# A change to a kernel

A Trainium2 kernel in raw Bass. Each change is traced through the code before it is run; then its result is given, and at the end why.

## The inputs

From the reference program:

~~~python
kernel_name = 'mk_decoder_postln_d2_seqx_r8_df1e29'
~~~

The reference program's inputs, by name, type and shape:

~~~text
x: float32 [1, 1024, 128]
ctx_1024: float32 [1, 6404, 128]
mask_BxS2_ik0: int32 [1, 6404]
L0_attn_W_qkv: float32 [384, 128]
L0_attn_W_out: float32 [128, 128]
L0_xattn_Wq: float32 [128, 128]
L0_xattn_bq: float32 [128]
L0_xattn_Wk: float32 [128, 128]
L0_xattn_bk: float32 [128]
L0_xattn_Wv: float32 [128, 128]
L0_xattn_bv: float32 [128]
L0_xattn_Wo: float32 [128, 128]
L0_xattn_bo: float32 [128]
L0_ffn_Wqkv: float32 [6, 128, 3072]
L0_ffn_q_scale: float32 [6, 64]
L0_ffn_k_scale: float32 [6, 64]
L0_ffn_Wo: float32 [6, 1024, 128]
L0_ffn_ln_g: float32 [6, 128]
L0_ffn_ln_b: float32 [6, 128]
L0_ffn_W1: float32 [6, 128, 682]
L0_ffn_b1: float32 [6, 682]
L0_ffn_W2: float32 [6, 341, 128]
L0_ffn_b2: float32 [6, 128]
L1_attn_qkv_w: float32 [384, 128]
L1_attn_q_norm_w: float32 [8]
L1_attn_q_norm_b: float32 [8]
L1_attn_k_norm_w: float32 [8]
L1_attn_k_norm_b: float32 [8]
L1_attn_proj_w: float32 [128, 128]
L1_attn_proj_b: float32 [128]
L1_xattn_Wq: float32 [128, 1024]
L1_xattn_Wk: float32 [128, 1024]
L1_xattn_Wv: float32 [128, 1024]
L1_xattn_Wo: float32 [1024, 128]
L1_xattn_bo: float32 [128]
L1_ffn_w_gate: float32 [384, 128]
L1_ffn_w_up: float32 [384, 128]
L1_ffn_w_down: float32 [128, 384]
~~~

## The kernel

This version passes the check below. Parts that the changes do not touch are left out, as marked.

~~~python
from contextlib import ExitStack
import numpy as np
import concourse.bass as bass
from concourse import mybir
F32 = mybir.dt.float32
F32R = mybir.dt.float32r
BF16 = mybir.dt.bfloat16
ALU = mybir.AluOpType
ACT = mybir.ActivationFunctionType
AX = mybir.AxisListType
P = 128
T = 1024
D = 128
NTOK = T // P
BANK = 512
EPS = 1e-5
MASKED = -1e30
KEYS = 6404
SMALL_HEADS = 16
SMALL_DIM = D // SMALL_HEADS
GROUP = 64
WIN = 32
LDIM = 64
LHEADS = 16
LINNER = LHEADS * LDIM
LPAIRS = LHEADS // 2
SPAN = P + WIN
HID = int(D * 4 * 2 / 3)
HCH = [(0, 128), (128, 128), (256, HID - 256)]
QDIM = 384
QBLOCK = 32
# ... lines 32 to 37 stand in the diff
        self.sems = []
        ctx.callback(self.clear_semaphores)
    def clear_semaphores(self):
        if self.sems:
            self.nc.clear_and_free_semaphores(self.sems)
            self.nc.all_engine_barrier()
    def sb(self, name, shape, dt=F32):
        return self.ctx.enter_context(self.nc.sbuf_tensor(f"{self.tag}_{name}", shape, dt))
    def ps(self, name, shape, dt=F32):
        return self.ctx.enter_context(self.nc.psum_tensor(f"{self.tag}_{name}", shape, dt))
    def sem(self, name):
        self.sems.append(self.nc.alloc_semaphore(f"{self.tag}_{name}"))
        return self.sems[-1]
class Norm:
    def __init__(self, s, name, z, out, ones, eps, psum, ready, ready_per, work=None):
        self.z, self.out, self.ones, self.eps, self.psum = z, out, ones, eps, psum
        self.ready, self.ready_per = ready, ready_per
        self.dev, self.sq = work or (s.sb(f"{name}_dev", [P, T]), s.sb(f"{name}_sq", [P, T]))
# ... lines 56 to 60 left out
        self.inv_done = s.sem(f"{name}_inv_done")
        self.gain_done = s.sem(f"{name}_gain_done")
        self.done = s.sem(f"{name}_done")
    def tensor(self, pe, i=None, c=1):
        pe.wait_ge(self.ready, at(i, self.ready_per, c))
        for h in range(2):
            last = pe.matmul(self.psum[:, h * BANK:(h + 1) * BANK], self.ones[:],
                             self.z[:, h * BANK:(h + 1) * BANK], start=True, stop=True)
        last.then_inc(self.mean_done, 1)
        pe.wait_ge(self.sq_done, at(i, 1, 1))
        for h in range(2):
            last = pe.matmul(self.psum[:, h * BANK:(h + 1) * BANK], self.ones[:],
                             self.sq[:, h * BANK:(h + 1) * BANK], start=True, stop=True)
        last.then_inc(self.var_done, 1)
    def vector(self, dve, i=None, gain=None, shift=None):
        dve.wait_ge(self.mean_done, at(i, 1, 1))
        dve.tensor_tensor(self.dev[:], self.z[:], self.psum[:], ALU.subtract).then_inc(self.dev_done, 1)
        dve.wait_ge(self.std_done, at(i, 1, 1))
        dve.reciprocal(self.sq[:], self.sq[:]).then_inc(self.inv_done, 1)
        dve.wait_ge(self.inv_done, at(i, 1, 1))
        if gain is None:
            dve.tensor_tensor(self.out[:], self.dev[:], self.sq[:], ALU.mult).then_inc(self.done, 1)
        else:
# ... lines 84 to 86 left out
            dve.tensor_scalar(self.out[:], self.dev[:], shift, None, ALU.add).then_inc(self.done, 1)
    def scalar(self, act, i=None):
        act.wait_ge(self.dev_done, at(i, 1, 1))
        act.activation(self.sq[:], self.dev[:], ACT.Square).then_inc(self.sq_done, 1)
        act.wait_ge(self.var_done, at(i, 1, 1))
        act.activation(self.sq[:], self.psum[:], ACT.Sqrt, bias=self.eps[:, 0:1]).then_inc(self.std_done, 1)
def load_stage(nc, A, g):
    with ExitStack() as ctx:
        s = Scope(nc, ctx, "load")
        loaded = s.sem("loaded")
        block = ctx.enter_context(nc.Block())
        @block.sync
        def _(sp):
            sp.dma_start(g.xT[:], A["xT"]).then_inc(loaded, 16)
            sp.dma_start(g.ident[:], A["ident"]).then_inc(loaded, 16)
            sp.wait_ge(loaded, 32)
        @block.vector
        def _(dve):
            dve.memset(g.mean_mat[:], 1.0 / D)
            dve.memset(g.eps[:], EPS)
def linear_attention_stage(nc, A, g):
    BUCKET = 64
    NB = T // BUCKET
    with ExitStack() as ctx:
# ... lines 111 to 120 left out
        sums = s.sb("sums", [P, NB, D + 1])
# ... lines 122 to 149 left out
        norm = Norm(s, "ln", z, g.xT, g.mean_mat, g.eps, norm_ps, z_done, 0)
        block = ctx.enter_context(nc.Block())
        heads = lambda ap: ap.rearrange("p (h e) -> p h e", e=SMALL_DIM)
        @block.sync
        def _(sp):
            sp.dma_start(w_qkv[:], A["W_qkvT"]).then_inc(loaded, 16)
            sp.dma_start(w_out[:], A["W_outT"]).then_inc(loaded, 16)
            sp.dma_start(same_head[:], A["same_head"]).then_inc(loaded, 16)
        @block.tensor
        def _(pe):
# ... lines 160 to 171 left out
            for n in range(NB):
                if n >= 2:
                    pe.wait_ge(sums_done, n - 1)
                lo = BUCKET * (n % 2)
# ... lines 176 to 257 left out
class Wide:
    def __init__(self, tag, keys, groups, heads, scale, q_src, k_src, v_src, biased, masked, ctx):
        self.tag, self.keys, self.groups, self.heads, self.scale = tag, keys, groups, heads, scale
        self.q_src, self.k_src, self.v_src = q_src, k_src, v_src
        self.biased, self.masked, self.ctx = biased, masked, ctx
def wide_attention_stage(nc, A, g, cfg):
    N, G, H = cfg.keys, cfg.groups, cfg.heads
    chunks = [(c, min(BANK, N - c)) for c in range(0, N, BANK)]
    wides = [(c, min(2 * BANK, N - c)) for c in range(0, N, 2 * BANK)]
    tiles = [(c, min(P, N - c)) for c in range(0, N, P)]
    vgroups = [tiles[c:c + 8] for c in range(0, len(tiles), 8)]
    NT, NCH, NW = len(tiles), len(chunks), len(wides)
    RING = NCH + len(vgroups)
    WCOLS = 2 * P + GROUP
    with ExitStack() as ctx:
        s = Scope(nc, ctx, cfg.tag)
        w = s.sb("w", [P, WCOLS + 2 + (GROUP if cfg.biased else 0)])
        w_o = s.sb("w_o", [P, P])
        bias_o = s.sb("bias_o", [P, 1])
        k_hl = s.sb("k_hl", [P, N], F32R)
        k_h1 = s.sb("k_h1", [P, N], F32R)
        v_h1 = s.sb("v_h1", [P, NT, P], F32R)
        v_l0 = s.sb("v_l0", [P, NT, P], F32R)
        q_hh = s.sb("q_hh", [P, T], F32R)
        q_lm = s.sb("q_lm", [P, T], F32R)
        p_full = s.sb("p_full", [P, 2, T])
        p_hi = s.sb("p_hi", [P, 2, T], F32R)
        p_lo = s.sb("p_lo", [P, 2, T], F32R)
        peaks = s.sb("peaks", [P, NTOK, NW])
        peak = s.sb("peak", [P, NTOK])
        inv = s.sb("inv", [GROUP, T])
# ... lines 289 to 302 left out
        acc = s.ps("acc", [P, T])
        aux = s.ps("aux", [P, T])
        pair = lambda j: score[:, 2 * (j % 2):2 * (j % 2) + 2, :]
        consts = s.sem("consts")
        ready = s.sem("ready")
        pool_set = s.sem("pool_set")
        w_loaded = s.sem("w_loaded")
# ... lines 310 to 314 left out
        hi_done = s.sem("hi_done")
# ... lines 316 to 323 left out
        s_ps = s.sem("s_ps")
        exp_done = s.sem("exp_done")
        lo_done = s.sem("lo_done")
        pv_done = s.sem("pv_done")
        inv_done = s.sem("inv_done")
        o_link = s.sem("o_link")
        o_done = s.sem("o_done")
        y_ps = s.sem("y_ps")
        y_sum = s.sem("y_sum")
        o_clear = s.sem("o_clear")
        norm = Norm(s, "ln", y, g.xT, g.mean_mat, g.eps, aux, y_sum, 0,
                    work=(p_full[:, 0, :], p_full[:, 1, :]))
        if cfg.ctx:
            ctxT = s.sb("ctxT", [P, N])
            ctx_loaded = s.sem("ctx_loaded")
            cfg.k_src = cfg.v_src = ctxT
        block = ctx.enter_context(nc.Block())
# ... lines 341 to 496 left out
        def _(pool):
            cells = ((k_h1[GROUP:P, :], 0.0), (v_l0[:, :, GROUP:P], 0.0), (v_h1[:, :, GROUP:P], 1.0),
                     (q_lm[GROUP:P, :], 0.0), (w_o[GROUP:P, :], 0.0), (k_h1[GROUP:GROUP + 1, :], 1.0))
            for n, (ap, value) in enumerate(cells):
                if n:
                    pool.wait_ge(pool_set, n)
                pool.memset(ap.bitcast(F32), value).then_inc(pool_set, 1)
            pool.wait_ge(pool_set, len(cells))
            pool.sem_inc(ready, 1)
# ... lines 506 to 603 left out
def masked_attention_stage(nc, A, g):
    NCH = A["mask_rows"].shape[0]
    G, H = D // GROUP, GROUP // SMALL_DIM
    HEADS = G * H
    NT = BANK // P
    TILES = HEADS * NT
    SCALE = SMALL_DIM ** -0.5
    with ExitStack() as outer:
        s = Scope(nc, outer, "msk")
        w = s.sb("w", [P, G, 2 * P + GROUP + 2 + GROUP])
        w_o = s.sb("w_o", [P, G, D])
        bias_o = s.sb("bias_o", [P, 1])
# ... lines 616 to 618 left out
        q_lm = s.sb("q_lm", [P, G, T], F32R)
        q_head = s.sb("q_head", [P, 2, T], F32R)
        top = s.sb("top", [P, NTOK, HEADS])
# ... lines 622 to 624 left out
        cols = lambda h: slice(h * BANK, (h + 1) * BANK)
# ... lines 626 to 629 left out
            consts = s.sb("consts", [NCH, 2 * NCH + 2])
# ... lines 631 to 641 left out
            def _(sp):
                for to, src in ((mask[:], A["mask_rows"]), (consts[:], A["chunk_consts"]),
                                (w[:], A["L0_xattn_w"].rearrange("o p n -> p o n")),
                                (w_o[0:GROUP], A["L0_xattn_wo"].rearrange("o p n -> p o n")),
                                (bias_o[:], A["L0_xattn_bo"]), (head_rows[:], A["head_rows"]),
                                (peak_rows[:], A["peak_rows"])):
                    sp.dma_start(to, src).then_inc(loaded, 16)
# ... lines 649 to 662 left out
            def _(act):
                for n in range(G):
                    act.wait_ge(q_done, n + 1)
                    act.activation(q_hi[:, n, :], q_ps[:, n, :], ACT.Identity, bias=w[:, n, BK - 1:BK])\
                       .then_inc(hi_done, 1)
            @block.gpsimd
            def _(pool):
                pool.memset(q_lm[GROUP:P, :, :].bitcast(F32), 0.0)
                pool.memset(w_o[GROUP:P, :, :], 0.0)
# ... lines 672 to 698 left out
        with ExitStack() as ctx:
            s = Scope(nc, ctx, "mx")
            keys = s.sb("keys", [P, BANK])
            k_hl = s.sb("k_hl", [P, G, BANK], F32R)
# ... lines 703 to 705 left out
            part = s.sb("part", [P, 2, NTOK])
            k_ps = s.ps("k_ps", [P, G, BANK])
            sc = s.ps("sc", [P, 2, 2, BANK])
# ... lines 709 to 713 left out
            def _(sp):
                with sp.Fori(0, count(sp)) as a:
                    c, start = chunk(sp, a)
                    sp.wait_ge(S["lo_done"], a * (G + 1) + 1)
                    sp.dma_start(keys[:], A["ctxT"][:, bass.ds(start, BANK)]).then_inc(S["loaded"], 16)
                    sp.dma_start(m_int[:], A["mask_rows"][bass.ds(c, 1), :]).then_inc(S["loaded"], 16)
# ... lines 720 to 741 left out
            def _(act):
                with act.Fori(0, count(act)) as a:
                    for n in range(G):
                        act.wait_ge(S["k_done"], a * G + (n + 1))
                        act.activation(k_hl[:, n, :], k_ps[:, n, :], ACT.Identity, bias=w[:, n, BK:BK + 1])\
                           .then_inc(S["hi_done"], 1)
# ... lines 748 to 750 left out
                dve.sem_inc(S["lo_done"], 1)
# ... lines 752 to 780 left out
        with ExitStack() as ctx:
            s = Scope(nc, ctx, "pv")
            keys = s.sb("keys", [P, BANK])
            k_hl = s.sb("k_hl", [P, G, BANK], F32R)
            k_h1 = s.sb("k_h1", [P, G, BANK], F32R)
            v_full = s.sb("v_full", [P, G, NT, GROUP])
            v_h1 = s.sb("v_h1", [P, G, NT, P], F32R)
            v_l0 = s.sb("v_l0", [P, G, NT, P], F32R)
# ... lines 789 to 791 left out
            p_full = s.sb("p_full", [P, 2, T])
            p_hi = s.sb("p_hi", [P, 2, T], F32R)
            p_lo = s.sb("p_lo", [P, 2, T], F32R)
            sums = s.sb("sums", [P, G, T])
            o = s.sb("o", [P, G, T])
            y = s.sb("y", [P, T])
            sc = s.ps("sc", [P, 4, BANK])
            acc = s.ps("acc", [P, 2, T])
# ... lines 800 to 803 left out
            norm = Norm(s, "ln", y, g.xT, g.mean_mat, g.eps, sc[:, 0:2, :].rearrange("p a b -> p (a b)"),
# ... lines 805 to 807 left out
            def _(sp):
                with sp.Fori(0, count(sp)) as a:
                    c, start = chunk(sp, a)
                    sp.wait_ge(S["proj_done"], a * (2 * G) + 1)
                    sp.dma_start(keys[:], A["ctxT"][:, bass.ds(start, BANK)]).then_inc(S["loaded"], 16)
                    sp.dma_start(m_int[:], A["mask_cols"][:, bass.ds(c * NT, NT)]).then_inc(S["loaded"], 16)
            @block.tensor
            def _(pe):
# ... lines 816 to 822 left out
                with pe.Fori(0, count(pe)) as a:
# ... lines 824 to 829 left out
                    for n in range(G):
                        for j in range(NT):
                            last = pe.matmul(sc[:, G + n, j * GROUP:(j + 1) * GROUP], keys[:, j * P:(j + 1) * P],
                                             w[:, n, 2 * P:2 * P + GROUP], start=True, stop=True,
                                             skip_group_check=True)
                        last.then_inc(S["proj_ps"], 1)
                    pe.wait_ge(S["proj_done"], a * (2 * G) + (2 * G + 1))
                    for x in range(TILES + 1):
                        hd, j = x // NT, x % NT
                        if x < TILES:
# ... lines 840 to 843 left out
                            key = slice(j * P, (j + 1) * P)
# ... lines 845 to 850 left out
                        if x >= 1:
# ... lines 852 to 856 left out
                            for h in range(2):
                                to = acc[:, hd % 2, cols(h)]
# ... lines 859 to 873 left out
            def _(act):
# ... lines 875 to 878 left out
                act.sem_inc(S["exp_done"], 1)
                with act.Fori(0, count(act)) as a:
                    for n in range(G):
                        act.wait_ge(S["proj_ps"], a * (2 * G) + (n + 1))
                        act.activation(k_hl[:, n, :], sc[:, n, :], ACT.Identity, bias=w[:, n, BK:BK + 1])\
                           .then_inc(S["hi_done"], 1)
                    for n in range(G):
                        act.wait_ge(S["vf_done"], a * G + (n + 1))
                        act.activation(v_h1[:, n, :, 0:GROUP], v_full[:, n, :, :], ACT.Identity)\
                           .then_inc(S["hi_done"], 1)
                    for x in range(TILES):
                        act.wait_ge(S["s_ps"], a * TILES + (x + 1))
                        if x >= 2:
                            act.wait_ge(S["pv_done"], a * TILES + (x - 1))
                        src = sc[:, 2 * (x % 2):2 * (x % 2) + 2, :]
# ... lines 894 to 896 left out
                        last.then_inc(S["exp_done"], 1)
                norm.scalar(act)
            @block.gpsimd
            def _(pool):
                cells = ((k_h1[GROUP:P], 0.0), (v_l0[:, :, :, GROUP:P], 0.0), (v_h1[:, :, :, GROUP:P], 1.0),
                         (k_h1[GROUP:GROUP + H], 1.0))
                for n, (ap, value) in enumerate(cells):
                    if n:
                        pool.wait_ge(S["pool_set"], n)
                    pool.memset(ap.bitcast(F32), value).then_inc(S["pool_set"], 1)
                pool.wait_ge(S["pool_set"], len(cells))
                pool.sem_inc(S["set_up"], 1)
            @block.vector
            def _(dve):
                dve.memset(sums[:], 0.0)
                dve.memset(o[:], 0.0).then_inc(S["set_up"], 1)
                dve.wait_ge(S["set_up"], 2)
                dve.wait_ge(S["top_row"], G)
                dve.sem_inc(S["proj_done"], 1)
                dve.sem_inc(S["acc_free"], 1)
                with dve.Fori(0, count(dve)) as a:
                    dve.wait_ge(S["loaded"], a * 32 + 32)
                    dve.tensor_scalar(m_key[:], m_int[:], 0.0, -3e38, ALU.is_equal, ALU.mult)
                    def head_queries(hd):
                        if hd >= 2:
                            dve.wait_ge(S["s_ps"], a * TILES + NT * (hd - 1))
# ... lines 923 to 926 left out
                    for n in range(G):
                        dve.wait_ge(S["hi_done"], a * (2 * G) + (n + 1))
                        dve.tensor_copy(k_h1[0:GROUP, n, :], k_hl[0:GROUP, n, :])
                        dve.scalar_tensor_tensor(out=k_hl[GROUP:P, n, :], in0=sc[GROUP:P, n, :],
                                                 scalar=w[GROUP:P, n, BK:BK + 1], in1=k_hl[GROUP:P, n, :],
                                                 op0=ALU.add, op1=ALU.subtract).then_inc(S["proj_done"], 1)
                    for n in range(G):
                        dve.wait_ge(S["proj_ps"], a * (2 * G) + (G + n + 1))
                        dve.tensor_tensor(v_full[:, n, :, :],
                                          sc[:, G + n, 0:NT * GROUP].rearrange("p (t e) -> p t e", e=GROUP),
                                          w[:, n, BV:BV + GROUP].unsqueeze(1).to_broadcast([P, NT, GROUP]), ALU.add)\
                           .then_inc(S["vf_done"], 1)
                    head_queries(0)
                    for n in range(G):
                        dve.wait_ge(S["hi_done"], a * (2 * G) + (G + n + 1))
                        dve.tensor_tensor(v_l0[:, n, :, 0:GROUP], v_full[:, n, :, :], v_h1[:, n, :, 0:GROUP],
                                          ALU.subtract).then_inc(S["proj_done"], 1)
                    def evacuate(hd):
                        dve.wait_ge(S["pv_done"], a * TILES + NT * (hd + 1))
                        dve.wait_ge(S["acc_free"], a * HEADS + (hd + 1))
                        dve.scalar_tensor_tensor(out=sums[:, hd // H, :], in0=acc[:, hd % 2, :],
                                                 scalar=head_rows[:, hd % H:hd % H + 1], in1=sums[:, hd // H, :],
                                                 op0=ALU.mult, op1=ALU.add).then_inc(S["acc_free"], 1)
                    for hd in range(HEADS):
                        if hd + 1 < HEADS:
                            head_queries(hd + 1)
                        for j in range(NT):
                            x = hd * NT + j
                            dve.wait_ge(S["exp_done"], a * TILES + (x + 2))
                            if x >= 2:
                                dve.wait_ge(S["pv_done"], a * TILES + (x - 1))
                            dve.tensor_tensor(p_lo[:, x % 2, :], p_full[:, x % 2, :], p_hi[:, x % 2, :],
                                              ALU.subtract).then_inc(S["lo_done"], 1)
# ... lines 960 to 963 left out
                inv = (y[0:GROUP, :], p_full[0:GROUP, 0, :])
                for n in range(G):
                    last = dve.reciprocal(inv[n], sums[GROUP:P, n, :])
                last.then_inc(S["inv_done"], 1)
                dve.wait_ge(S["inv_done"], 1)
                for n in range(G):
                    last = dve.tensor_tensor(o[0:GROUP, n, :], sums[0:GROUP, n, :],
                                             inv[n], ALU.mult)
                last.then_inc(S["o_done"], 1)
                dve.wait_ge(S["o_done"], 1)
                dve.wait_ge(S["y_ps"], 1)
# ... lines 975 to 980 stand in the diff
        s = Scope(nc, ctx, "pre")
        w_qk = s.sb("w_qk", [P, 2 * D])
        gain = s.sb("gain", [P, 2 * D])
        shift = s.sb("shift", [P, 2 * D])
        qk = s.sb("qk", [P, NTOK, 2 * D])
        sq = s.sb("sq", [P, NTOK, 2 * D])
        mean = s.sb("mean", [P, NTOK * HD])
        std = s.sb("std", [P, NTOK * HD])
        kmean = s.sb("kmean", [P, 1])
        qk_ps = s.ps("qk_ps", [P, 4, BANK])
        tr_ps = s.ps("tr_ps", [P, 2 * T])
# ... lines 992 to 1000 left out
        block = ctx.enter_context(nc.Block())
        heads = lambda ap: ap.rearrange("p t (h e) -> p (t h) e", e=SMALL_DIM)
        spread = lambda ap: ap.unsqueeze(2).to_broadcast([P, NTOK * HD, SMALL_DIM])
        @block.sync
        def _(sp):
            sp.dma_start(w_qk[:], A["L1_w_qkT"]).then_inc(loaded, 16)
            sp.dma_start(gain[:], A["L1_gain"]).then_inc(loaded, 16)
            sp.dma_start(shift[:], A["L1_shift"]).then_inc(loaded, 16)
        @block.tensor
        def _(pe):
            pe.wait_ge(loaded, 48)
            for t in range(NTOK):
                pe.matmul(qk_ps[:, t // 2, (t % 2) * 2 * D:(t % 2 + 1) * 2 * D], g.xT[:, t * P:(t + 1) * P],
                          w_qk[:], start=True, stop=True, skip_group_check=True).then_inc(qk_done, 1)
            pe.wait_ge(normed, 1)
            for a in range(2):
                for t in range(NTOK):
                    last = pe.transpose(tr_ps[:, a * T + t * P:a * T + (t + 1) * P], qk[:, t, a * D:(a + 1) * D],
                                        g.ident[:])
                last.then_inc(tr_done, 1)
        @block.scalar
        def _(act):
            act.wait_ge(dev_done, 1)
            act.activation(sq[:], qk[:], ACT.Square).then_inc(sq_done, 1)
            act.wait_ge(var_done, 1)
            act.activation(std[:], std[:], ACT.Sqrt, bias=g.eps[:, 0:1], scale=1.0 / SMALL_DIM).then_inc(std_done, 1)
        @block.vector
        def _(dve):
# ... lines 1029 to 1034 left out
            src = qk_ps[:].rearrange("p a (b h e) -> p (a b h) e", b=2, e=SMALL_DIM)
            linked(dve.tensor_reduce(mean[:], src, AX.X, ALU.add))
            linked(dve.tensor_scalar(mean[:], mean[:], 1.0 / SMALL_DIM, None, ALU.mult))
            dve.tensor_tensor(heads(qk[:]), src, spread(mean[:]), ALU.subtract).then_inc(dev_done, 1)
            dve.wait_ge(sq_done, 1)
            dve.tensor_reduce(std[:], heads(sq[:]), AX.X, ALU.add).then_inc(var_done, 1)
# ... lines 1041 to 1053 left out
def local_stage(nc, A, g):
    L = A["L0_ffn_w"].shape[0]
    with ExitStack() as ctx:
        s = Scope(nc, ctx, "loc")
        w_qkv = s.sb("w_qkv", [P, 3 * LINNER])
        w_o = s.sb("w_o", [P, LPAIRS, D])
# ... lines 1060 to 1088 left out
        sc = s.ps("sc", [P, 2, BANK])
# ... lines 1090 to 1093 left out
        S = {n: s.sem(n) for n in names}
        norm_in = s.sem("norm_in")
        norm = Norm(s, "ln", xs[:, WIN:WIN + T], xn, g.mean_mat, g.eps, sc[:].rearrange("p a b -> p (a b)"),
# ... lines 1097 to 1103 left out
        block = ctx.enter_context(nc.Block())
        @block.sync
        def _(sp):
            sp.dma_start(rope[:], A["rope"]).then_inc(S["consts"], 16)
            sp.dma_start(band[:], A["band"]).then_inc(S["consts"], 16)
            with sp.Fori(0, L) as i:
                sp.wait_ge(S["w_free"], i)
                for to, name, view in ((w_qkv, "L0_ffn_w", "o p n -> (o p) n"), (w_1, "L0_ffn_w1", "o p n -> (o p) n"),
                                       (w_o, "L0_ffn_wo", "o p c n -> (o p) c n"),
                                       (w_2, "L0_ffn_w2", "o p c n -> (o p) c n"),
                                       (vec, "L0_ffn_vec", "o p n -> (o p) n"),
                                       (scales, "L0_ffn_scales", "o p c n -> (o p) c n")):
                    src = A[name][bass.ds(i, 1)]
                    sp.dma_start(to[:], src.rearrange(view)).then_inc(S["w_loaded"], 16)
        NDMA = 6
        def items():
# ... lines 1120 to 1207 left out
        def _(act):
            act.wait_ge(S["setup"], 4)
            with act.Fori(0, L) as i:
                for t in range(NTOK):
# ... lines 1212 to 1233 left out
                    for b in range(2):
                        x = TR * t + 2 + b
                        act.wait_ge(S["tr_ps"], i * (TR * NTOK) + (x + 1))
                        for odd in range(2):
                            rows = slice(64 * odd, 64 * odd + 64)
                            keys = tr[rows, x % 2, :].rearrange("p (c q) -> p c q", q=P)
# ... lines 1240 to 1376 left out
def quantised_stage(nc, A, g):
    NQ = QDIM // P
    with ExitStack() as ctx:
# ... lines 1380 to 1385 left out
        up = s.sb("up", [P, NQ, T])
        gate = s.sb("gate", [P, NQ, T])
        sig = s.sb("sig", [P, NQ, T])
        part = s.sb("part", [P, 2])
        top = s.sb("top", [P, 1])
        step = s.sb("step", [P, 2])
# ... lines 1392 to 1396 left out
        S = {n: s.sem(n) for n in names}
        norm = Norm(s, "ln", z, x, g.mean_mat, g.eps, big[:, 0, :], S["z_done"], 0)
        block = ctx.enter_context(nc.Block())
        @block.sync
        def _(sp):
            for n, name in enumerate(("q_gate", "q_up", "q_down")):
                sp.dma_start(raw[:, n * QDIM:(n + 1) * QDIM], A[name]).then_inc(S["loaded"], 16)
            sp.wait_ge(norm.done, 1)
            sp.dma_start(A["outT"], x[:]).then_inc(S["stored"], 16)
            sp.wait_ge(S["stored"], 16)
# ... lines 1407 to 1433 left out
        def _(act):
            for n in range(3):
                act.wait_ge(S["tr_ps"], n + 1)
                act.activation(wT[:, n * NQ:(n + 1) * NQ, :],
                               tr[:, 0:NQ * P].rearrange("p (c o) -> p c o", o=P), ACT.Copy).then_inc(S["wT_done"], 1)
            act.wait_ge(S["sig_in"], 1)
            act.activation(sig[:], gate[:], ACT.Sigmoid).then_inc(S["sig_done"], 1)
            norm.scalar(act)
        @block.gpsimd
        def _(pool):
            for n in range(5):
                pool.wait_ge(S["top_in"], n + 1)
                pool.partition_all_reduce(top[:], part[:, 0:1], P, bass.bass_isa.ReduceOp.max)\
                    .then_inc(S["top_done"], 1)
        @block.vector
        def _(dve):
# ... lines 1450 to 1460 left out
            def act_qdq(src, dst, axis):
# ... lines 1462 to 1465 left out
                dve.tensor_tensor(part[:, 0:1], part[:, 0:1], part[:, 1:2], ALU.max).then_inc(S["top_in"], 1)
                dve.wait_ge(S["top_done"], n_top[0])
# ... lines 1468 to 1484 left out
            dve.memset(part[:, 1:2], 0.0).then_inc(S["x_done"], 1)
            dve.wait_ge(S["up_ps"], 1)
            linked(dve.tensor_copy(up[:], big[:]))
            dve.memset(part[:, 1:2], 0.0).then_inc(S["up_read"], 1)
# ... lines 1489 to 1491 left out
            act_qdq(gate[:], gate[:], AX.XY)
            dve.memset(part[:, 1:2], 0.0).then_inc(S["sig_in"], 1)
# ... lines 1494 to 1497 left out
            act_qdq(gate[:], gate[:], AX.XY)
            linked(dve.tensor_tensor(gate[:], gate[:], up[:], ALU.mult))
            act_qdq(gate[:], gate[:], AX.XY)
            dve.memset(part[:, 1:2], 0.0).then_inc(S["o_done"], 1)
            dve.wait_ge(S["y_ps"], 1)
            dve.tensor_tensor(z[:], g.xT[:], tr[:], ALU.add).then_inc(S["z_done"], 1)
            norm.vector(dve)
class Globals:
    pass
def decoder(nc, A, stages):
    with ExitStack() as ctx:
        g = Globals()
        s = Scope(nc, ctx, "all")
        g.xT = s.sb("xT", [P, T])
        g.ident = s.sb("ident", [P, P])
        g.mean_mat = s.sb("mean_mat", [P, P])
        g.eps = s.sb("eps", [P, 1])
        keys = KEYS
# ... lines 1516 to 1520 left out
        if "C" in stages:
            local_stage(nc, A, g)
        if "D" in stages:
            with ExitStack() as inner:
                s = Scope(nc, inner, "mid")
                g.qnT = s.sb("qnT", [P, T])
                g.knT = s.sb("knT", [P, T])
                small_heads_prologue(nc, A, g)
# ... lines 1529 to 1536 stand in the diff
            with ExitStack() as inner:
                s = Scope(nc, inner, "dump")
                stored = s.sem("stored")
                block = inner.enter_context(nc.Block())
                @block.sync
                def _(sp):
                    sp.dma_start(A["outT"], g.xT[:]).then_inc(stored, 16)
                    sp.wait_ge(stored, 16)
def layouts(x):
    x = {k: np.asarray(v) for k, v in x.items()}
    a = {}
    a["xT"] = x["x"][0].T
    keys = x["mask_BxS2_ik0"].shape[1]
    padded = -(-keys // BANK) * BANK
    a["ctxT"] = np.zeros((D, padded), np.float32)
    a["ctxT"][:, :keys] = x["ctx_1024"][0].T
    mask = np.zeros(padded, np.int32)
    mask[:keys] = x["mask_BxS2_ik0"][0]
# ... lines 1555 to 1559 left out
    a["ident"] = np.eye(P, dtype=np.float32)
# ... lines 1561 to 1567 left out
    def groups(n, wq, wk, wv, wo, extra=()):
        cols = lambda w, i: w[:, i * GROUP:(i + 1) * GROUP]
        packed = [np.concatenate([cols(wq, i), cols(wq, i), cols(wk, i), cols(wk, i), cols(wv, i)]
                                 + [e(i) for e in extra], axis=1) for i in range(n)]
        return np.stack(packed), wo.reshape(n, GROUP, D)
# ... lines 1573 to 1575 left out
    a["L0_xattn_w"], a["L0_xattn_wo"] = groups(
        2, x["L0_xattn_Wq"], x["L0_xattn_Wk"], x["L0_xattn_Wv"], x["L0_xattn_Wo"],
        (lambda i: twice(bq, i), lambda i: twice(bk, i), lambda i: np.tile(bv[i * GROUP:(i + 1) * GROUP], (P, 1))))
    a["L0_xattn_bo"] = col(x["L0_xattn_bo"])
    zero2 = (lambda i: np.zeros((P, 2), np.float32),)
    eye = np.eye(D, dtype=np.float32)
    qkv = x["L1_attn_qkv_w"].T
    a["L1_attn_w"], a["L1_attn_wo"] = groups(2, eye, eye, qkv[:, 2 * D:], x["L1_attn_proj_w"].T, zero2)
    a["L1_attn_bo"] = col(x["L1_attn_proj_b"])
# ... lines 1585 to 1592 stand in the diff
    t = np.arange(T, dtype=np.float32)
    freqs = (t[:, None] * inv_freq[None, :]).astype(np.float32)
    freqs = np.concatenate([freqs, freqs], -1)
    base = ((half + np.float32(0.4 * LDIM)) / np.float32(1.4 * LDIM)).astype(np.float32)
    power = ((t - T // 2) / (WIN // 2)).astype(np.float32)
    scale = (base[None, :] ** power[:, None]).astype(np.float32)
    scale = np.concatenate([scale, scale], -1)
    sign = np.where(np.arange(LDIM) < LDIM // 2, np.float32(-1), np.float32(1))
    cos, sin = np.cos(freqs), np.sin(freqs) * sign
    inv = np.float32(1.0) / scale
    tables = np.stack([cos * scale, sin * scale, cos * inv, sin * inv]).astype(np.float32)
    a["rope"] = tables.reshape(4, NTOK, P, LDIM).transpose(2, 0, 1, 3)
# ... lines 1605 to 1614 left out
    for n, (lo, m) in enumerate(HCH):
        w2[:, 0:m, n, :] = x["L0_ffn_W2"][:, lo:lo + m, :]
        vec[:, 0:m, n] = x["L0_ffn_b1"][:, lo:lo + m]
        vec[:, 0:m, 3 + n] = x["L0_ffn_b1"][:, HID + lo:HID + lo + m]
    for n, name in enumerate(("ln_g", "ln_b", "b2")):
# ... lines 1620 to 1629 left out
    return {k: np.ascontiguousarray(v) for k, v in a.items()}
def kernel(**inputs):
# ... lines 1632 to 1635 left out
    A = {k: nc.dram_tensor(f"in_{k}", v.shape, mybir.dt.from_np(v.dtype), kind="ExternalInput").ap()
         for k, v in arrays.items()}
    A["outT"] = nc.dram_tensor("outT", (D, T), F32, kind="ExternalOutput").ap()
# ... lines 1639 to 1641 left out
~~~

## The check

Each version is built for the chip and then run in the instruction-level simulator with its race detector on. The run must end, and the outputs must be finite and agree with the reference within bounds. A version can fail by a data race, a semaphore race, a deadlock, NaN or inf, wrong values, a read of memory that it has not written, or a refusal by the build. The simulator fills memory that was never written with NaN and refuses most reads of bytes that still belong to an earlier tile. The race detector takes semaphore waits and drains, with what follows from them, as order. Queue order serves between TensorE's matmuls and transposes, except in the row-tile case below; on another engine it does not order a compute instruction's write after an earlier compute instruction's read, whatever the distance. It also counts as data races, when nothing orders them, two engines on one PSUM bank and 32-partition quadrant, reads included; two matmuls from different row tiles of one tiling mode into one bank and quadrant; and two Pool instructions in which different Q7 cores both read or both write the same 16 partitions, the cores being counted from each operand's start partition. A wait on an engine's compute instruction covers its earlier compute instructions. Most reads of SBUF or PSUM bytes last written under another tensor's name are refused, padding included.

## Change 1, to the kernel above

~~~diff
--- before.py
+++ after.py
@@ -32,6 +32,14 @@
 ROUND = 1.5 * 2.0 ** 23
 def at(i, per, c):
     return c if i is None else i * per + c
+def runs(tiles):
+    out = []
+    for n, (_, size) in enumerate(tiles):
+        if out and out[-1][0] == size:
+            out[-1] = (size, out[-1][1], n + 1)
+        else:
+            out.append((size, n, n + 1))
+    return out
 class Scope:
     def __init__(self, nc, ctx, tag):
         self.nc, self.ctx, self.tag = nc, ctx, tag
@@ -975,6 +983,325 @@
                 dve.scalar_tensor_tensor(out=y[:], in0=acc[:, 0, :], scalar=bias_o[:, 0:1], in1=g.xT[:],
                                          op0=ALU.add, op1=ALU.add).then_inc(S["z_done"], 1)
                 norm.vector(dve)
+def context_attention_stage(nc, A, g):
+    N, G = KEYS, D * 8 // GROUP
+    chunks = [(c, min(BANK, N - c)) for c in range(0, N, BANK)]
+    tiles = [(c, min(P, N - c)) for c in range(0, N, P)]
+    NT, NCH, PER = len(tiles), len(chunks), BANK // P
+    SCALE = GROUP ** -0.5
+    chunk_tiles = [tiles[PER * c:PER * c + PER] for c in range(NCH)]
+    def schedule(sums, fills):
+        steps = [[] for _ in range(NT + 10)]
+        if fills:
+            steps[2] += [("Q", 0, 0)]
+            steps[3] += [("Q", 1, 0)]
+            for c in range(NCH):
+                at_step = PER * c + PER
+                steps[at_step] += [("K", c, 0)]
+                steps[at_step + 1] += [("M", c, 0), ("M", c, 1)]
+                steps[at_step + 2] += [("V", c, 0), ("M", c, 2), ("M", c, 3)]
+                steps[at_step + 3] += [("M", c, 4), ("M", c, 5)]
+                steps[at_step + 4] = [("M", c, 6), ("M", c, 7)] + steps[at_step + 4]
+        if sums:
+            steps[NT + 3] += [("U", 0, 0)]
+            steps[NT + 5] += [("I", 0, 0), ("I", 1, 0)]
+        if fills:
+            steps[NT + 6] += [("T", 0, 0), ("T", 1, 0)]
+        if sums:
+            steps[NT + 7] += [("Y", 0, 0), ("Y", 1, 0)]
+        x, out = 0, []
+        for step in steps:
+            out.append([(x + n, *item) for n, item in enumerate(step)])
+            x += len(step)
+        return out, x
+    parts = [(False, True), (True, True), (True, False)]
+    tables = [schedule(*p) for p in parts]
+    X0, X1 = tables[0][1], tables[1][1]
+    HI = 2 + 2 * NCH
+    LOOPS = G - 1
+    with ExitStack() as ctx:
+        s = Scope(nc, ctx, "ctx")
+        ctxT = s.sb("ctxT", [P, N])
+        w = s.sb("w", [P, 3 * P])
+        w_o = s.sb("w_o", [P, P])
+        bias_o = s.sb("bias_o", [P, 1])
+        k_hl = s.sb("k_hl", [P, N], F32R)
+        k_h1 = s.sb("k_h1", [P, N], F32R)
+        v_h1 = s.sb("v_h1", [P, NT, P], F32R)
+        v_l0 = s.sb("v_l0", [P, NT, P], F32R)
+        next_hh = s.sb("next_hh", [P, T], F32R)
+        next_lo = s.sb("next_lo", [GROUP, T], F32R)
+        q_hh = s.sb("q_hh", [P, T], F32R)
+        q_lm = s.sb("q_lm", [P, T], F32R)
+        p_full = s.sb("p_full", [P, 2, T])
+        p_hi = s.sb("p_hi", [P, 2, T], F32R)
+        p_lo = s.sb("p_lo", [P, 2, T], F32R)
+        part = s.sb("part", [P, 2, NTOK])
+        top = s.sb("top", [P, NTOK])
+        one = s.sb("one", [P, 1])
+        whole = s.sb("whole", [P, T])
+        inv = s.sb("inv", [P, NTOK])
+        o = s.sb("o", [P, T])
+        y = s.sb("y", [P, T])
+        sc = s.ps("sc", [P, 4, BANK])
+        acc = s.ps("acc", [P, T])
+        ring = s.ps("ring", [P, 2, BANK])
+        names = ("consts", "set_up", "pool_set", "w_loaded", "wo_loaded", "ctx_loaded", "ring_ps", "ring_free",
+                 "hi_done", "part_done", "top_done", "inv_done", "q_copied", "s_ps", "exp_hi_done", "exp_done",
+                 "lo_done", "pv_hi_done", "pv_lo_done", "acc_copied", "y_ps", "y_sum")
+        S = {n: s.sem(n) for n in names}
+        norm = Norm(s, "ln", y, g.xT, g.mean_mat, g.eps, acc, S["y_sum"], 0,
+                    work=(p_full[:, 0, :], p_full[:, 1, :]))
+        block = ctx.enter_context(nc.Block())
+        cols = lambda h: slice(h * BANK, (h + 1) * BANK)
+        def run(eng, body):
+            body(None, *parts[0], tables[0][0], 0, 0)
+            with eng.Fori(0, LOOPS) as i:
+                body(i, *parts[1], tables[1][0], X0, 0)
+            body(None, *parts[2], tables[2][0], X0 + LOOPS * X1, LOOPS)
+        def turn(i, per, before, c):
+            return before + c if i is None else i * per + (before + c)
+        @block.sync
+        def _(sp):
+            sp.dma_start(w[:], A["L1_xattn_w"][0]).then_inc(S["w_loaded"], 16)
+            for c, width in chunks:
+                sp.dma_start(ctxT[:, c:c + width], A["ctxT"][:, c:c + width]).then_inc(S["ctx_loaded"], 16)
+                if c == 0:
+                    sp.dma_start(bias_o[:], A["L1_xattn_bo"]).then_inc(S["consts"], 16)
+                    sp.dma_start(w_o[0:GROUP, :], A["L1_xattn_wo"][0]).then_inc(S["wo_loaded"], 16)
+                sp.wait_ge(S["ctx_loaded"], 16 * (c // BANK + 1))
+            with sp.Fori(0, LOOPS) as i:
+                sp.wait_ge(S["q_copied"], i + 1)
+                sp.dma_start(w[:], A["L1_xattn_w"][bass.ds(i + 1, 1), :, :].rearrange("o p n -> (o p) n"))\
+                  .then_inc(S["w_loaded"], 16)
+                sp.wait_ge(S["y_ps"], i + 1)
+                sp.dma_start(w_o[0:GROUP, :], A["L1_xattn_wo"][bass.ds(i + 1, 1), :, :].rearrange("o p n -> (o p) n"))\
+                  .then_inc(S["wo_loaded"], 16)
+        @block.tensor
+        def _(pe):
+            pe.wait_ge(S["set_up"], 2)
+            def body(i, sums, fills, steps, x0, h0):
+                n = lambda per, c: turn(i, per, h0 * per, c)
+                r = lambda x: turn(i, X1, x0, x)
+                if sums:
+                    pe.wait_ge(S["q_copied"], n(1, 1))
+                    pe.wait_ge(S["ring_free"], r(0))
+                for j, items in enumerate(steps):
+                    if sums and j < NT:
+                        c, size = tiles[j]
+                        if j >= 2:
+                            pe.wait_ge(S["exp_done"], n(NT, j - 1))
+                        for h in range(2):
+                            to = sc[0:size, 2 * (j % 2) + h, :]
+                            pe.matmul(to, k_hl[:, c:c + size], q_hh[:, cols(h)], start=True, stop=False)
+                            last = pe.matmul(to, k_h1[:, c:c + size], q_lm[:, cols(h)], start=False, stop=True)
+                        last.then_inc(S["s_ps"], 1)
+                    if sums and 2 <= j < NT + 2:
+                        t = j - 2
+                        c, size = tiles[t]
+                        pe.wait_ge(S["lo_done"], n(NT, t + 1))
+                        for h in range(2):
+                            last = pe.matmul(acc[:, cols(h)], v_h1[0:size, t, :], p_lo[0:size, t % 2, cols(h)],
+                                             start=False, stop=(t == NT - 1), skip_group_check=True)
+                        last.then_inc(S["pv_lo_done"], 1)
+                    if sums and 1 <= j < NT + 1:
+                        t = j - 1
+                        c, size = tiles[t]
+                        pe.wait_ge(S["exp_hi_done"], n(NT, t + 1))
+                        for h in range(2):
+                            pe.matmul(acc[:, cols(h)], v_h1[0:size, t, :], p_hi[0:size, t % 2, cols(h)],
+                                      start=(t == 0), stop=False, skip_group_check=True)
+                            last = pe.matmul(acc[:, cols(h)], v_l0[0:size, t, :], p_hi[0:size, t % 2, cols(h)],
+                                             start=False, stop=False, skip_group_check=True)
+                        last.then_inc(S["pv_hi_done"], 1)
+                    for x, kind, c, t in items:
+                        b = (x0 + x) % 2
+                        if x0 + x >= 2:
+                            pe.wait_ge(S["ring_free"], r(x - 1))
+                        if kind == "Q":
+                            if c == 0:
+                                pe.wait_ge(S["w_loaded"], turn(i, 16, 0 if i is None else 16, 16))
+                            last = pe.matmul(ring[:, b, :], w[:, 0:P], g.xT[:, cols(c)], start=True, stop=True)
+                        elif kind == "K":
+                            lo, width = chunks[c]
+                            if i is None:
+                                pe.wait_ge(S["ctx_loaded"], 16 * (c + 1))
+                            last = pe.matmul(ring[:, b, 0:width], w[:, P:2 * P], ctxT[:, lo:lo + width],
+                                             start=True, stop=True)
+                        elif kind == "V":
+                            for m, (lo, size) in enumerate(chunk_tiles[c]):
+                                last = pe.matmul(ring[0:size, b, m * P:(m + 1) * P], ctxT[:, lo:lo + size],
+                                                 w[:, 2 * P:3 * P], start=True, stop=True, skip_group_check=True)
+                        elif kind == "M":
+                            lo, width = chunks[c]
+                            if t == 0:
+                                pe.wait_ge(S["ring_free"], r(x))
+                            last = pe.matmul(ring[:, b, 0:width], next_hh[:, t * P:(t + 1) * P],
+                                             k_hl[:, lo:lo + width], start=True, stop=True)
+                        elif kind == "T":
+                            if c == 0:
+                                pe.wait_ge(S["top_done"], turn(i, NCH, 0 if i is None else NCH, NCH))
+                            for m in range(4):
+                                last = pe.matmul(ring[:, b, m * P:(m + 1) * P],
+                                                 top[:, 4 * c + m:4 * c + m + 1].to_broadcast([P, P]), g.ident[:],
+                                                 start=True, stop=True, skip_group_check=True)
+                        elif kind == "U":
+                            pe.wait_ge(S["acc_copied"], n(1, 1))
+                            for m in range(NTOK):
+                                last = pe.matmul(ring[:, b, m:m + 1], whole[GROUP:GROUP + 1, m * P:(m + 1) * P],
+                                                 one[GROUP:GROUP + 1, :], start=True, stop=True,
+                                                 skip_group_check=True)
+                        elif kind == "I":
+                            if c == 0:
+                                pe.wait_ge(S["inv_done"], n(1, 1))
+                            for m in range(4):
+                                last = pe.matmul(ring[:, b, m * P:(m + 1) * P],
+                                                 inv[:, 4 * c + m:4 * c + m + 1].to_broadcast([P, P]), g.ident[:],
+                                                 start=True, stop=True, skip_group_check=True)
+                        elif kind == "Y":
+                            if c == 0:
+                                pe.wait_ge(S["wo_loaded"], n(16, 16))
+                                pe.wait_ge(S["ring_free"], r(x))
+                            last = pe.matmul(ring[:, b, :], w_o[:], o[:, cols(c)], start=True, stop=True)
+                            if c == 1:
+                                last.then_inc(S["y_ps"], 1)
+                                last = None
+                        if last is None:
+                            pe.wait_ge(S["y_ps"], n(1, 1))
+                            pe.sem_inc(S["ring_ps"], 1)
+                        else:
+                            last.then_inc(S["ring_ps"], 1)
+            run(pe, body)
+            norm.tensor(pe, c=2 * G + 1)
+        @block.scalar
+        def _(act):
+            act.wait_ge(S["set_up"], 2)
+            def body(i, sums, fills, steps, x0, h0):
+                n = lambda per, c: turn(i, per, h0 * per, c)
+                r = lambda x: turn(i, X1, x0, x)
+                for j, items in enumerate(steps):
+                    if sums and j < NT:
+                        c, size = tiles[j]
+                        src = sc[0:size, 2 * (j % 2):2 * (j % 2) + 2, :]
+                        act.wait_ge(S["s_ps"], n(NT, j + 1))
+                        if j >= 2:
+                            act.wait_ge(S["pv_hi_done"], n(NT, j - 1))
+                            act.wait_ge(S["lo_done"], n(NT, j - 1))
+                        for to, sem in ((p_hi, "exp_hi_done"), (p_full, "exp_done")):
+                            act.activation(to[0:size, j % 2, :].rearrange("p (a b) -> p a b", a=2), src, ACT.Exp,
+                                           scale=SCALE).then_inc(S[sem], 1)
+                    if sums and j == NT + 1:
+                        act.wait_ge(S["pv_lo_done"], n(NT, NT))
+                        act.activation(whole[:], acc[:], ACT.Copy).then_inc(S["acc_copied"], 1)
+                    for x, kind, c, t in items:
+                        b = (x0 + x) % 2
+                        if kind in "QKV":
+                            act.wait_ge(S["ring_ps"], r(x + 1))
+                        if kind == "Q":
+                            act.activation(next_hh[:, cols(c)], ring[:, b, :], ACT.Copy).then_inc(S["hi_done"], 1)
+                        elif kind == "K":
+                            lo, width = chunks[c]
+                            act.activation(k_hl[:, lo:lo + width], ring[:, b, 0:width], ACT.Copy)\
+                               .then_inc(S["hi_done"], 1)
+                        elif kind == "V":
+                            for size, lo, hi in runs(chunk_tiles[c]):
+                                src = ring[0:size, b, lo * P:hi * P].rearrange("p (t e) -> p t e", e=P)
+                                last = act.activation(v_h1[0:size, PER * c + lo:PER * c + hi, 0:GROUP],
+                                                      src[:, :, 0:GROUP], ACT.Copy)
+                            last.then_inc(S["hi_done"], 1)
+                        elif kind == "T" and c == 0:
+                            act.wait_ge(S["ring_ps"], r(x + 1))
+                            act.activation(q_hh[:], next_hh[:], ACT.Copy)
+                            act.activation(q_lm[0:GROUP, :], next_lo[:], ACT.Copy).then_inc(S["q_copied"], 1)
+            run(act, body)
+            norm.scalar(act)
+        @block.gpsimd
+        def _(pool):
+            cells = ((k_h1[GROUP:P, :], 0.0), (k_h1[GROUP:GROUP + 1, :], 1.0), (v_l0[:, :, GROUP:P], 0.0),
+                     (v_h1[:, :, GROUP:P], 1.0), (q_lm[GROUP:P, :], 0.0), (w_o[GROUP:P, :], 0.0))
+            for n, (ap, value) in enumerate(cells):
+                if n:
+                    pool.wait_ge(S["pool_set"], n)
+                pool.memset(ap.bitcast(F32), value).then_inc(S["pool_set"], 1)
+            pool.wait_ge(S["pool_set"], len(cells))
+            pool.sem_inc(S["set_up"], 1)
+        @block.vector
+        def _(dve):
+            dve.memset(one[:], 1.0)
+            dve.memset(o[:], 0.0).then_inc(S["set_up"], 1)
+            dve.wait_ge(S["set_up"], 2)
+            dve.wait_ge(S["consts"], 16)
+            dve.tensor_scalar(y[:], g.xT[:], bias_o[:, 0:1], None, ALU.add).then_inc(S["y_sum"], 1)
+            def body(i, sums, fills, steps, x0, h0):
+                n = lambda per, c: turn(i, per, h0 * per, c)
+                r = lambda x: turn(i, X1, x0, x)
+                fill = lambda per, c: turn(i, per, 0 if i is None else per, c)
+                hi = 0
+                for j, items in enumerate(steps):
+                    for x, kind, c, t in items:
+                        b = (x0 + x) % 2
+                        if kind in "QKV":
+                            hi += 1
+                            dve.wait_ge(S["hi_done"], fill(HI, hi))
+                        else:
+                            dve.wait_ge(S["ring_ps"], r(x + 1))
+                        if kind == "Q":
+                            last = dve.tensor_tensor(next_lo[:, cols(c)], ring[0:GROUP, b, :],
+                                                     next_hh[0:GROUP, cols(c)], ALU.subtract)
+                        elif kind == "K":
+                            lo, width = chunks[c]
+                            key = slice(lo, lo + width)
+                            dve.tensor_copy(k_h1[0:GROUP, key], k_hl[0:GROUP, key])
+                            last = dve.tensor_tensor(k_hl[GROUP:P, key], ring[GROUP:P, b, 0:width],
+                                                     k_hl[GROUP:P, key], ALU.subtract)
+                        elif kind == "V":
+                            for size, lo, up in runs(chunk_tiles[c]):
+                                src = ring[0:size, b, lo * P:up * P].rearrange("p (t e) -> p t e", e=P)
+                                at_tile = slice(PER * c + lo, PER * c + up)
+                                last = dve.tensor_tensor(v_l0[0:size, at_tile, 0:GROUP], src[:, :, 0:GROUP],
+                                                         v_h1[0:size, at_tile, 0:GROUP], ALU.subtract)
+                        elif kind == "M":
+                            width = chunks[c][1]
+                            if t == 0 and c >= 2:
+                                dve.wait_ge(S["top_done"], fill(NCH, c - 1))
+                            last = dve.tensor_reduce(part[:, c % 2, t:t + 1], ring[:, b, 0:width], AX.X, ALU.max)
+                        elif kind == "T":
+                            last = dve.tensor_scalar(q_lm[GROUP:GROUP + 1, cols(c)], ring[GROUP:GROUP + 1, b, :],
+                                                     -1.0, None, ALU.mult)
+                        elif kind == "U":
+                            dve.reciprocal(inv[:], ring[:, b, 0:NTOK]).then_inc(S["inv_done"], 1)
+                            dve.wait_ge(S["inv_done"], n(1, 1))
+                            dve.sem_inc(S["ring_free"], 1)
+                            last = None
+                        elif kind == "I":
+                            last = dve.tensor_tensor(o[0:GROUP, cols(c)], whole[0:GROUP, cols(c)],
+                                                     ring[0:GROUP, b, :], ALU.mult)
+                        elif kind == "Y":
+                            dve.wait_ge(S["y_sum"], n(2, 1 + c))
+                            dve.tensor_tensor(y[:, cols(c)], y[:, cols(c)], ring[:, b, :], ALU.add)\
+                               .then_inc(S["y_sum"], 1)
+                            dve.wait_ge(S["y_sum"], n(2, 2 + c))
+                            dve.sem_inc(S["ring_free"], 1)
+                            last = None
+                        if last is not None:
+                            last.then_inc(S["ring_free"], 1)
+                        if kind == "M" and t == NTOK - 1:
+                            dve.wait_ge(S["ring_free"], r(x + 1))
+                            if c == 0:
+                                last = dve.tensor_copy(top[:], part[:, 0, :])
+                            else:
+                                dve.wait_ge(S["top_done"], fill(NCH, c))
+                                last = dve.tensor_tensor(top[:], top[:], part[:, c % 2, :], ALU.max)
+                            last.then_inc(S["top_done"], 1)
+                    if sums and j < NT:
+                        c, size = tiles[j]
+                        dve.wait_ge(S["exp_done"], n(NT, j + 1))
+                        if j >= 2:
+                            dve.wait_ge(S["pv_lo_done"], n(NT, j - 1))
+                        dve.tensor_tensor(p_lo[0:size, j % 2, :], p_full[0:size, j % 2, :], p_hi[0:size, j % 2, :],
+                                          ALU.subtract).then_inc(S["lo_done"], 1)
+            run(dve, body)
+            norm.vector(dve)
 def small_heads_prologue(nc, A, g):
     HD = SMALL_HEADS * 2
     with ExitStack() as ctx:
@@ -1529,8 +1856,7 @@
                 wide_attention_stage(nc, A, g, Wide("L1_attn", T, 2, 8, SMALL_DIM ** -0.5, g.qnT, g.knT, g.xT,
                                                     biased=False, masked=False, ctx=False))
         if "E" in stages:
-            wide_attention_stage(nc, A, g, Wide("L1_xattn", keys, 16, 1, GROUP ** -0.5, g.xT, None, None,
-                                                biased=False, masked=False, ctx=True))
+            context_attention_stage(nc, A, g)
         if "F" in stages:
             quantised_stage(nc, A, g)
         else:
@@ -1585,8 +1911,9 @@
     a["L1_w_qkT"] = qkv[:, :2 * D]
     for name, kind in (("L1_gain", "w"), ("L1_shift", "b")):
         a[name] = np.tile(np.concatenate([np.tile(x[f"L1_attn_{n}_norm_{kind}"], SMALL_HEADS) for n in "qk"]), (P, 1))
-    a["L1_xattn_w"], a["L1_xattn_wo"] = groups(16, x["L1_xattn_Wq"], x["L1_xattn_Wk"], x["L1_xattn_Wv"],
-                                               x["L1_xattn_Wo"], zero2)
+    a["L1_xattn_w"], a["L1_xattn_wo"] = groups(
+        16, x["L1_xattn_Wq"], x["L1_xattn_Wk"], x["L1_xattn_Wv"], x["L1_xattn_Wo"],
+        (lambda i: x["L1_xattn_Wv"][:, i * GROUP:(i + 1) * GROUP],))
     a["L1_xattn_bo"] = col(x["L1_xattn_bo"])
     half = np.arange(0, LDIM, 2, dtype=np.float32)
     inv_freq = (np.float32(1.0) / np.float32(10000.0) ** (half / np.float32(LDIM))).astype(np.float32)
~~~

### Trace

1. Hunks in order.
 - `runs` groups tiles of equal size.
 - `context_attention_stage` adds SBUF tensors, PSUM `sc` (4 banks), `acc` (2), `ring` (2), 22 semaphores plus those of `Norm`, and a software pipeline over 16 heads with static item tables.
 - Stage "E" calls it in place of `wide_attention_stage`.
 - `L1_xattn_w` takes a second copy of Wv in place of `zero2`.

2. Shapes. N=6404 gives 13 chunks (12 of 512, one of 260) and 51 tiles (50 of 128, one of 4). Packed columns are 6*64=384, which equals `w`'s `3 * P`. `zero2` is still used by `L1_attn_w`. PSUM is 4+2+2=8 banks, an exact fit. SBUF per partition is three 25616s, two 26112s, seven 4096s, three 8192s and about 2200 more, near 184.5 KB, plus globals near 5.1 KB; that is well under 208 KiB.

3. Item tables. The first part has 2 Q + 13*(K, V, 8 M) + 2 T = 134 items, the middle part 139, the last part 5. `HI` = 28 = 2+13+13, matching the `hi_done` increments, one per Q, K and V (V increments on its last run only). In DVE the V loop names its bound `up`, so the `hi` counter survives.

4. Is the ring parity broken, since 139 is odd? Inside the loop b=(134+x)%2 is fixed. Item 138 uses bank 0, and the next trip's item 0 uses bank 0 too. The ordinary wait `r(x - 1)` would cover only item 137. At body start, however, `pe.wait_ge(S["ring_free"], r(0))` demands every earlier item: 134 at i=0, 273 at i=1, 2219 before the last part. Bank reuse is therefore ordered at each seam; within a body banks alternate and item x waits for x-2.

5. Ring readers. For Q, K and V, ScalarE waits `ring_ps` and reads, and VectorE reads only after `hi_done`; `ring_free` comes from VectorE afterwards. No two engines meet in one bank. U and Y raise `ring_free` by `sem_inc`, but only after waiting on `inv_done` or `y_sum` of their own instruction. Y's second `ring_ps` also follows a wait on `y_ps`.

6. Refill against use: can K chunk c overwrite `k_hl` tiles still being scored? K c sits at step 4c+4. PE issues scores for tile 4c+4 first, then the K matmul, and ScalarE waits for that matmul's `ring_ps`. Tiles 4c..4c+3 were read earlier in the PE queue. V c at step 4c+6 follows lo t=4c+4 and hi t=4c+5, so `v_h1`/`v_l0` are past use. For c=12 the steps are 52 and 54, past t=50. M t=0 waits `r(x)`, hence K's VectorE half is written.

7. Queries. `next_hh` is rewritten by Q of the next trip; its readers are M matmuls (PE order, then `ring_ps`) and ScalarE's own copy to `q_hh`. That same-engine write after read needs a semaphore: `q_copied` goes to PE, which issues Q, whose `ring_ps` ScalarE awaits. It holds. `next_lo`'s reader is covered likewise before `hi_done` lets VectorE write. `q_hh`/`q_lm` are rewritten after T, which PE issues after all scores; the next scores wait `q_copied` and `r(0)`, so row 64 of both halves is ready.

8. Maximum. `part` slot c%2 is rewritten after `top_done` >= fill(13,c-1), meaning the fold of c-2 has finished. The fold waits `ring_free` r(x+1) for the last reduction, and `fill(NCH, c)` before updating `top` in place. For c=0 of the next fill the earlier read of `top` by T is covered by T's `ring_ps`. T waits 13 or i*13+26. All 13 folds are counted.

9. Softmax pipeline. `sc` reuse waits `exp_done` j-1, the second of two activations. `p_hi` reuse waits `pv_hi_done` and `lo_done` j-1; `p_lo` waits `pv_lo_done` j-1. For j=0 and 1 of the next trip, `s_ps` follows PE's whole previous trip, in which `lo_done` was consumed, and `q_copied` follows all earlier Exps. hi t=0 at step 1 uses `start=True` before lo t=0 at step 2; lo t=50 at step 52 stops the group. The next start waits `exp_hi_done`, which ScalarE issues after copying `acc` to `whole`.

10. Operands. The 4-row last tile is read only as `[0:size]`, so unwritten rows of tile 50 are never touched; `runs` yields (128,0,2),(4,2,3). U contracts one row at partition 64 with `one[64:65]`; all eight use the same row tile, write separate columns, and the bank was freed by semaphore. That answers the row-tile rule. Broadcast stationary operands have step 0 along the free dimension only; the Trainium skill's partition rule concerns dim 0, untouched here. VectorE inputs take at most one PSUM tensor each, as the Trainium skill requires in its PSUM page. GpSimd touches SBUF only and waits between memsets.

11. DMA and end counts. `w` for head i+1 loads after `q_copied` i+1, when Q, K and V of head i are done; PE wants i*16+32. `w_o` loads after `y_ps` i+1; the last Y wants 256 = 16 loads. `y_sum` totals 1+32=33, matching `c=2 * G + 1`. Each wait in Y is 2i+1+c, then 2i+2+c. `q_copied` totals 16, as the last part wants.

12. Could the engines block each other? VectorE does the step's items before its lo of tile j; PE needs that lo only at step j+2. ScalarE's Exp j needs scores issued at the start of PE's step j and products of j-2. U at step 54 needs `acc_copied` from ScalarE step 52, before its K item, after PE's lo at step 52. SP loads `w` before waiting for `y_ps`. Each wait points to earlier work.

13. Values. Scores are hi·hi+lo·hi+hi·lo minus a maximum without the lo query part; a small excess, and rounding of the maximum, cancels between numerator and sum. `o[0:64]` times `w_o` with zero rows above is the projection; 16 heads add into `y`, which starts as residual plus bias. `w_o` rows and `k_h1` row 64 are set before use by `set_up` = 2.

14. Nothing found fails. The riskiest new access is the first ring item of a loop trip, on the bank just used by Y; `pe.wait_ge(S["ring_free"], r(0))` closes it. Residual risk lies in builder checks on broadcast stationary operands and the single-row matmul. The forecast is a pass.

Verdict before the run: it passes the check (chance of passing: 82 in 100).

### Result

The version passed the check.

## Why change 1 passed

A near version failed with a data race:

~~~text
RaceCondition: Single-core race (core 0)
READ(ctx_q_lm) without proper synchronization with prior op WRITE(ctx_q_lm) which is DVE instruction #3899, but this READ is only synchronized with DVE instructions through #3898.
Prior Instruction I-12406 : DVE TensorScalarPtr wait:S[ctx_ring_ps]>=133 out=[dt.float32r@ctx_q_lm_set+65536:[[1024, 1], [1, 512]]] in=[dt.float32@ctx_ring_set+65536:[[1024, 1], [1, 512]], -1] op0=AluOpType.mult reverse0=False op1=AluOpType.bypass reverse1=False apply_transpose=False is_tensor_scalar_addr=False is_scalar_tensor_tensor=False is_tensor_tensor_scan=False negate_second_output=False  update:S[ctx_ring_free]++1
[cut]
~~~

From that version to this one:

~~~diff
--- before.py
+++ after.py
@@ -1086,4 +1086,5 @@
                 if sums:
                     pe.wait_ge(S["q_copied"], n(1, 1))
+                    pe.wait_ge(S["ring_free"], r(0))
                 for j, items in enumerate(steps):
                     if sums and j < NT:
~~~

The weak place is the seam from the first part into the loop. `q_lm` has two writers in a "T" step. ScalarE copies rows 0 to 63 and raises `q_copied`; VectorE writes row 64 with `dve.tensor_scalar(q_lm[GROUP:GROUP + 1, cols(c)], ...` and raises only `ring_free`. ScalarE waits for T's `ring_ps`, not for VectorE, so `q_copied` says nothing about row 64.

The next scores read all of `q_lm` from step 0 on. `pe.wait_ge(S["ring_free"], r(0))` orders them: 134 at the first loop seam, which counts both T items.

The near version lacks only that line. Its message names the VectorE write behind `ring_ps>=133`: first part, item 132, T with `c == 0`, offset 65536 = row 64 times 1024, columns 0 to 511. The PE read was ordered only through VectorE #3898. The reader is likely the first score matmul using `q_lm[:, cols(0)]`; the printed message does not name it.

From step 3 on, PE's wait on `lo_done` for tile 0, which stands in step 2 after that step's scores, would cover VectorE's earlier items anyway, so the exposed reads are the scores of steps 0 to 2 (not run). The deciding rule, that one engine's semaphore does not order another engine's write that the first engine has not waited for, comes from the message and the code, and agrees with the skill pages on unsynchronised engines.

On a chip. No chip run of this version is shown, and a pass in the simulator leaves that open.

The trace in hindsight. Step 7 decided it: "the next scores wait `q_copied` and `r(0)`, so row 64 of both halves is ready" is exactly the dependency in the message. Recounted and correct: 134, 139 and 5 items, 28 for `HI`, 134/273/2219 for `r(0)`, 22 semaphores, 33 for `y_sum`, 256 for `wo_loaded`.

Step 14 is false in naming "the first ring item of a loop trip, on the bank just used by Y": in the first trip, item 134 takes bank 0, last used by T item 132, and no Y has yet run. In the first trip the early score reads were the exposed access, since the first ring item comes after the tile 0 `lo_done` wait.

The pass settles step 14's doubt about broadcast stationary operands and the single-row matmul, for build and simulator only. Step 7's list of `next_hh`'s readers is incomplete: VectorE also reads it in each Q item, for `next_lo`; PE's later `ring_free` waits cover that read, so the step's conclusion stands. The steps that decided the result rested on no left-out lines.

To carry over. When a software pipeline crosses a loop seam and one operand is filled by two engines, check that the first reader's waits count the last write of each engine, not only the one whose semaphore is named for the operand.
